# A change to a kernel

A Trainium2 kernel in raw Bass. Each change is traced through the code before it is run; then its result is given, and at the end why.

## The inputs

From the reference program:

~~~python
kernel_name = 'mk_gnn_resnorm_d4_gnn_r64_e3e996'
~~~

The reference program's inputs, by name, type and shape:

~~~text
x: float32 [100000, 16]
src: int32 [50000]
dst: int32 [50000]
edge_attr_16: float32 [50000, 16]
edge_type_8: int32 [50000]
L0_gnn_W_msg: float32 [16, 256]
L0_gnn_b_msg: float32 [256]
L0_gnn_W_attn: float32 [16, 256]
L0_gnn_b_attn: float32 [256]
L1_gnn_W_tp: float32 [16, 16, 16]
L1_gnn_weight: float32 [16, 16]
L1_gnn_bias: float32 [16]
L2_gnn_eps1: float32 []
L2_gnn_w1a: float32 [16, 16]
L2_gnn_b1a: float32 [16]
L2_gnn_w1b: float32 [16, 16]
L2_gnn_b1b: float32 [16]
L2_gnn_eps2: float32 []
L2_gnn_w2a: float32 [16, 16]
L2_gnn_b2a: float32 [16]
L2_gnn_w2b: float32 [16, 16]
L2_gnn_b2b: float32 [16]
L3_gnn_edge_emb: float32 [8, 256]
L3_gnn_w_ih: float32 [48, 16]
L3_gnn_w_hh: float32 [48, 16]
L3_gnn_b_ih: float32 [48]
L3_gnn_b_hh: float32 [48]
~~~

## The kernel

This version passes the check below. Parts that the changes do not touch are left out, as marked.

~~~python
from contextlib import ExitStack
import concourse.bass as bass
from concourse import mybir
FP32 = mybir.dt.float32
BF16 = mybir.dt.bfloat16
I32 = mybir.dt.int32
FP16 = mybir.dt.float16
ALU = mybir.AluOpType
ACT = mybir.ActivationFunctionType
AX = mybir.AxisListType.X
P = 128
F = 16
N_NODES = 100000
N_EDGES = 50000
TYPES = 8
# ... lines 16 to 19 left out
PACK = P // F
PACKS = SLOTS // PACK
W = SLOTS * F
ET = 512
TILES = -(-N_EDGES // ET)
EP = TILES * ET
SUB = ET // P
CH = 2
PARTS = 3
GJ = 7
G = GJ * P
# ... lines 31 to 51 left out
C_ID, C_TRI, C_BLK, C_TRASH, C_IOTA, C_SELO = 0, 128, 128 + G, 136 + G, 136 + G + GJ, 144 + G + GJ
C_N = C_SELO + F
# ... lines 54 to 57 left out
def build_program(nc, x, ef, wlog, repcon, src_t, dst_t, next_t, src_row, dst_row, prev_row, type_row, first_row,
# ... lines 59 to 61 left out
    with ctx:
        def sb(name, shape, dt=FP32):
            return ctx.enter_context(nc.sbuf_tensor(name, shape, dt))
        def sem(name):
            return ctx.enter_context(nc.semaphore(name))
        def pair(name):
            return [sem(name + "0"), sem(name + "1")]
# ... lines 69 to 76 left out
        cst = sb("cst", [P, C_N])
        prm = sb("prm", [P, A_N])
        repsel = sb("repsel", [PARTS * F, CH * P], BF16)
        identb = sb("identb", [P, P], BF16)
# ... lines 81 to 87 stand in the diff
        acc = arena[:, 0:(BLOCKS + 1) * P]
        x1s = acc
        prm16 = arena[0:F, 0:F + F * P]
        repf = arena[0:PARTS * F, 3 * UNIT:3 * UNIT + CH * P]
        node_of = arena[:, 4 * UNIT:5 * UNIT]
        unit = [arena[:, k * UNIT:(k + 1) * UNIT] for k in range(N_UNITS - 2)]
        spare = [arena[:, k * UNIT:(k + 1) * UNIT] for k in range(N_ACC, N_UNITS)]
        spare += [extra[:, k * UNIT:(k + 1) * UNIT] for k in range(8)]
# ... lines 96 to 98 left out
        early = arena[:, 6 * UNIT:12 * UNIT]
# ... lines 100 to 113 left out
        picks = sb("picks", [1, SLOT_GROUPS, SG + 1], I32)
        relp = sb("relp", [P, SN])
        relj = sb("relj", [P, SN])
# ... lines 117 to 123 stand in the diff
        xg = sb("xg", [P, 2 * SUB, F])
# ... lines 125 to 134 stand in the diff
        qq = longs[8]
        by_half = lambda t: t.rearrange("p (h e) -> p h e", h=CH)
        body = lambda t: by_half(t)[:, :, 1:ET + 1]
        lead = lambda t: by_half(t)[:, :, 0:1]
        final = lambda t: by_half(t)[:, :, ET:ET + 1]
        at_mx = (N_UNITS - 2) * UNIT
        mx = [arena[:, at_mx + b * (UNIT + 2):at_mx + (b + 1) * (UNIT + 2)].rearrange("p (h e) -> p h e", h=CH)
# ... lines 142 to 152 left out
        ain = [sb(f"ain{b}", [P, W]) for b in range(2)]
        yout = [sb(f"yout{b}", [P, W]) for b in range(2)]
# ... lines 155 to 160 left out
        bdg = [sb(f"bdg{k}", [P, 4 * P]) for k in range(2)]
        bgate = sb("bgate", [P, 4, F])
        flat = lambda t: t.rearrange("p a b -> p (a b)")
# ... lines 164 to 169 stand in the diff
        red = [extra[:, COLS * F + b * SG * F:COLS * F + (b + 1) * SG * F] for b in range(2)]
        turned_oneh, xblk = ([spare[2 * k + b] for b in range(2)] for k in range(2))
        masked = spare[4]
        rel_row = [spare[5 + b][:, 0:UNIT // 2].bitcast(BF16) for b in range(2)]
        dy = extra[:, 0:COLS * F].rearrange("p (t f) -> p t f", f=F)
        jmask = sb("jmask", [P, SLOT_GROUPS * SG * PACK], BF16)
        io_8 = sb("io_8", [P, P])
        tmask = [sb(f"tmask{b}", [P, SG, TYPES]) for b in range(2)]
        oneh, placed, zt = ([spare[2 * k + b] for b in range(2)] for k in range(3))
        ztT = [spare[6], extra[:, COLS * F:COLS * F + UNIT]]
        sq = tile_of(0)
        sq_first = extra[:, 7 * UNIT:7 * UNIT + W]
        rin = [edge_in[:, b * 2 * ET:b * 2 * ET + W] for b in range(2)]
# ... lines 183 to 185 left out
        gate_set = [extra[:, 0:4 * UNIT], arena[:, (N_ACC + 1) * UNIT:(N_ACC + 5) * UNIT]]
        gates = [[t[:, a * UNIT:a * UNIT + W] for a in range(4)] for t in gate_set]
# ... lines 188 to 190 left out
        raw, pool_prod = ([spare[a][:, 0:512], spare[a][:, 512:1024], spare[8][:, 512 * k:512 * (k + 1)]]
                          for k, a in enumerate((6, 7)))
        ps = [ctx.enter_context(nc.psum_tensor(f"ps{k}", [P, 1024], FP32)) for k in range(4)]
# ... lines 194 to 199 stand in the diff
        k_same, k_far, k_m, k_idx = (sem(n) for n in ("k_same", "k_far", "k_m", "k_idx"))
        tables_out, next_in = sem("tables_out"), sem("next_in")
# ... lines 202 to 210 stand in the diff
        ft_ps, ft_sb = sem("ft_ps"), sem("ft_sb")
        ft_scattered = pair("ft_scattered")
        sum_in, rel_in, added = pair("sum_in"), pair("rel_in"), [sem(f"added{k}") for k in range(TABLES)]
        y_zero, blk_done, turned_done, expand_ps, masked_done, red_done, y_done_all = (
            sem(n) for n in ("y_zero", "blk_done", "turned_done", "expand_ps", "masked_done", "red_done", "y_done_all"))
        first_in, row_made, counted, v_shift, v_ones, v_n, v_t, v_b, v_idx = (
            sem(n) for n in ("first_in", "row_made", "counted", "v_shift", "v_ones", "v_n", "v_t", "v_b", "v_idx"))
        v_rows, v_rel, v_cast, v_turned, v_off, slots_done, offs_in, src_in, type_in = (
            sem(n) for n in ("v_rows", "v_rel", "v_cast", "v_turned", "v_off", "slots_done", "offs_in",
                             "src_in", "type_in"))
        d_gathered = [sem(f"d_gathered{q}") for q in range(QUEUE)]
        picked, tiles_ready, io_done, mask_done, y_copied = (
            sem(n) for n in ("picked", "tiles_ready", "io_done", "mask_done", "y_copied"))
        oneh_done, placed_done, slot_ps, acc_done = (
            sem(n) for n in ("oneh_done", "placed_done", "slot_ps", "acc_done"))
        kcf_done, eq_done, kdf_done, kmd_done, sidx_done, comb_ps, comb_sb = (
            sem(n) for n in ("kcf_done", "eq_done", "kdf_done", "kmd_done", "sidx_done", "comb_ps", "comb_sb"))
        tmask_done, zt_done, ztT_ps, ztT_sb, ym_ps, msg_done = (
            sem(n) for n in ("tmask_done", "zt_done", "ztT_ps", "ztT_sb", "ym_ps", "msg_done"))
# ... lines 230 to 236 left out
        w_mean, x1_folded, x1b_out = sem("w_mean"), sem("x1_folded"), pair("x1b_out")
        node_in, late_in, stored = pair("node_in"), pair("late_in"), pair("stored")
        v_done, s_own, s_xm, s_sq, s_ln, s_sd, y_done = (
            sem(n) for n in ("v_done", "s_own", "s_xm", "s_sq", "s_ln", "s_sd", "y_done"))
        b_tps, b_tsb, b_ps, b_pool, b_z = (
            sem(n) for n in ("b_tps", "b_tsb", "b_ps", "b_pool", "b_z"))
        b_read = [sem(f"b_read{k}") for k in range(4)]
        g_y, g_tps, g_tsb, g_hps, g_hsb, g_ops, g_o = (
            sem(n) for n in ("g_y", "g_tps", "g_tsb", "g_hps", "g_hsb", "g_ops", "g_o"))
        l_max, l_zc, l_ex, l_se, l_ln, l_t = (sem(n) for n in ("l_max", "l_zc", "l_ex", "l_se", "l_ln", "l_t"))
        u_tps, u_tsb, u_ps, u_g, u_sig, u_rh, u_in, u_n, u_zx, u_zd = (
            sem(n) for n in ("u_tps", "u_tsb", "u_ps", "u_g", "u_sig", "u_rh", "u_in", "u_n", "u_zx", "u_zd"))
        def static(i):
            return isinstance(i, int)
        def inside(i, c, n):
            return not static(i) or 0 <= 2 * i + c < n
        def later(i, c, least=0):
            return not static(i) or 2 * i + c >= least
# ... lines 255 to 270 left out
        def nth(i, c):
            return i + c // 2
# ... lines 273 to 308 left out
        def x1_of(i, c):
            return x1s[:, bass.ds((2 * i + c) * W, W)]
        def multiply(eng, o, products, x_tile, g, k):
            s0 = g * PACK + 2 * k
            return eng.tensor_tensor(o.rearrange("p (s w u) -> p s w u", s=2, u=F),
                                     products.rearrange("p (s w u) -> p s w u", s=2, u=F),
# ... lines 315 to 320 stand in the diff
        node_store = [None, x2_t, h_t, x3_t, out]
        loads_before = [sum(len(n) for n in node_loads[:k]) * NODE_HALF for k in range(NODE_PHASES + 1)]
        def node_count(ph, i, c):
            return NODE_TILES * ph + 2 * i + c
        def acc_of(i, c):
            return acc[:, bass.ds((2 * i + c) * W, W)]
        def wait_sums(eng, k):
            eng.wait_ge(acc_done, (ACC_ZEROS + SG * SLOT_GROUPS) * (k + 1))
        def wait_late(eng, ph, i, c):
            eng.wait_ge(late_in[c % 2], 16 * nth(i, c) + 16 * (NODE_HALF * max(ph - 2, 0) + 1))
        def wait_loaded(eng, ph, i, c):
            eng.wait_ge(node_in[c % 2], 16 * loads_before[ph] + 16 * len(node_loads[ph]) * (nth(i, c) + 1))
        @block.sync
        def _(sp):
            def wait(sem_, value):
                sp.wait_ge(sem_, value)
                if not static(value):
                    sp.nop(nofuse=True)
            sp.dma_start(srci[:, :], src_t).then_inc(src_in, 16)
            sp.dma_start(ka, dst_row.rearrange("(p c) -> p c", p=P)).then_inc(keys_in, 16)
            sp.dma_start(kb, prev_row.rearrange("(p c) -> p c", p=P)).then_inc(keys_in, 16)
            sp.dma_start(vrow, first_row.rearrange("(a n) -> a n", a=1).broadcast_to((P, COLS))).then_inc(first_in, 16)
            sp.dma_start(kdst, dst_t).then_inc(next_in, 16)
            sp.dma_start(knext, next_t).then_inc(next_in, 16)
# ... lines 345 to 351 stand in the diff
                sp.dma_start(growt[0:TILES, q * P:(q + 1) * P].bitcast(I32),
                             type_row.rearrange("(q t e) -> q t e", q=SQ, e=P)[q]).then_inc(type_in, 16)
            wait(zero_made, 2)
            wait(k_far, 1)
            sp.dma_start(far_row[0:EP].rearrange("(p c) -> p c", p=P), kt).then_inc(tables_out, 16)
            sp.dma_start(far_row[EP:EP + 1].rearrange("(a n) -> a n", a=1), zero[0:1, 0:1]).then_inc(tables_out, 16)
            wait(row_made, 1)
            sp.dma_start(slot_rows, sl_row[:, :]).then_inc(tables_out, 16)
            wait(tables_out, 48)
            sp.dma_start(offs[:, :], slot_rows.rearrange("(b a) p -> b (a p)", b=1)).then_inc(offs_in, 16)
            wait(v_cast, 4)
            sp.dma_start(rel_t.rearrange("(q p) e -> p q e", p=P), rel_b.rearrange("p (q e) -> p q e", q=SQ)
                         ).then_inc(tables_out, 16)
            def load_step(i, c):
# ... lines 366 to 374 stand in the diff
                    for t in range(3 * c, min(3 * c + 3, NODE_TILES)):
                        sp.dma_start(rows(ft_t, 0, t), tiled(zero[:, :])).then_inc(ft_zero, 16)
                if not static(i) and c == 0:
                    for k in range(TABLES):
                        sp.dma_start(sums[k][bass.ds((i - LOOP_FROM // 2) * CLEAR_ROWS, CLEAR_ROWS), :]
                                     .rearrange("(p k) f -> p (k f)", p=P), zero[:, 0:CLEAR_SLOTS * F]
                                     ).then_inc(sums_zero, 16)
            softmax_steps(sp, load_step)
            def gin_stage(ph):
                def load(t):
                    if t < NODE_TILES:
                        for buf, table in node_loads[ph]:
                            sp.dma_start(tiled(buf[t % 2][:, :]), rows(table, 0, t)).then_inc(node_in[t % 2], 16)
                def load_late(t):
                    if ph in late_loads and t < NODE_TILES:
                        buf, table = late_loads[ph]
                        sp.dma_start(tiled(buf[t % 2][:, :]), rows(table, 0, t)).then_inc(late_in[t % 2], 16)
# ... lines 392 to 395 left out
                for t in range(NODE_TILES + 2):
                    if t + 2 < NODE_TILES:
                        wait(g_y, NODE_TILES * (ph - 2) + t + 1)
# ... lines 399 to 402 left out
                    if ph in late_loads and n + 2 < NODE_TILES:
                        wait(l_t, n + 1)
                        load_late(n + 2)
                    wait(y_done, node_count(ph, 0, n) + 1)
                    sp.dma_start(rows(node_store[ph], 0, n), tiled(yout[n % 2][:, :])).then_inc(stored[n % 2], 16)
                for b in range(2):
                    wait(stored[b], 16 * NODE_HALF * ph)
            def node_stage(ph):
                def load_one(i, c, buf, table, done):
                    sp.dma_start(tiled(buf[c][:, :]), rows(table, i, c)).then_inc(done[c], 16)
# ... lines 413 to 449 left out
            def first_norm_and_sum_by_source(key_t, key_row):
# ... lines 451 to 455 left out
                def load_keys(i, c):
# ... lines 457 to 461 left out
                    cols = bass.ds((2 * i + c) * GJ, GJ)
# ... lines 463 to 498 left out
            def sum_by_destination(k):
                for g in range(TILE_GROUPS):
                    n = TILE_GROUPS * k + g
                    wait(d_gathered[n % QUEUE], 16 * SG * (n // QUEUE + 1))
                    sp.nop(nofuse=True).then_inc(tiles_ready, 1)
            for b in range(2):
                wait(ft_scattered[b], 16 * SUB * TILES // 2)
            first_norm_and_sum_by_source(src_t, src_row)
            for k in range(TABLES):
                wait(added[k], 16 * landed(k, 0, GROUPS))
            for b in range(2):
                wait(x1b_out[b], 16 * NODE_HALF)
# ... lines 511 to 515 left out
        def _(pool):
# ... lines 517 to 519 left out
            def row_gathers():
                pool.wait_ge(v_idx, 1)
                for q in range(SQ):
                    pool.indirect_dma_start(grow[:, q * P:(q + 1) * P].bitcast(I32), None,
                                            dst_row.rearrange("(t e) -> t e", e=P),
                                            bass.IndirectOffsetOnAxis(ap=sl_ti[:, q:q + 1], axis=0)
                                            ).then_inc(v_rows, 16)
            def step(i, c):
                if inside(i, c - 5, TILES):
                    b = (c - 5) % 2
                    if not later(i, c - 5, 1):
                        pool.wait_ge(ft_zero, 16 * NODE_TILES)
                    pool.wait_ge(ft_sb, 2 * i + c - 5 + 1)
                    pool.wait_ge(fidx_made, 2 * i + c - 5 + 1)
                    pool.nop(nofuse=True)
# ... lines 535 to 542 stand in the diff
                pool.wait_ge(xidx_made, nth(i, c) + 1)
                if later(i, c, 2):
                    pool.wait_ge(split_done, 2 * nth(i, c) - 1)
                pool.nop(nofuse=True)
                for k in range(2 * SUB):
                    pool.indirect_dma_start(xg[:, k, :], None, x,
                                            bass.IndirectOffsetOnAxis(ap=xidx[:, k:k + 1], axis=0)
                                            ).then_inc(x_gathered, 16)
            gather(0, 0)
            row_gathers()
            gather(0, 2)
# ... lines 554 to 556 left out
            def first_adds(n):
                _, at = nc.values_load_multi_w_load_instructions(
# ... lines 559 to 608 left out
            def gin_second(t):
# ... lines 610 to 616 left out
                pool.tensor_tensor(vvs[b], zcs[b], ain[b][:, :], ALU.add).then_inc(l_t, 1)
                pool.wait_ge(l_t, t + 1)
                pool.wait_ge(l_ln, t + 1)
                pool.tensor_tensor(by_slot, by_slot, st[:, 5, :].unsqueeze(2).broadcast_to((P, SLOTS, F)),
                                   ALU.subtract).then_inc(v_done, 1)
# ... lines 622 to 630 left out
            for n in range(POOL_FROM, SLOT_GROUPS):
# ... lines 632 to 634 left out
                pool.tensor_tensor(
                    placed[b].rearrange("p (s j f) -> p s j f", s=SG, f=F),
                    jmask[:, n * SG * PACK:(n + 1) * SG * PACK].rearrange("p (s j) -> p s j", s=SG)
                    .unsqueeze(3).broadcast_to((P, SG, PACK, F)),
                    y_last[b].rearrange("p (s f) -> p s f", s=SG).unsqueeze(2).broadcast_to((P, SG, PACK, F)),
                    ALU.mult).then_inc(placed_done, 1)
        @block.scalar
        def _(act):
            def step(i, c):
                b = c % 2
                n = 2 * i + c
                if inside(i, c, TILES):
# ... lines 647 to 656 stand in the diff
                    act.wait_ge(num_done, n - 1)
                    act.activation(lead(qq), final(num[b]), ACT.Copy).then_inc(q_first, 1)
                if inside(i, c - 4, TILES):
                    act.wait_ge(ft_ps, 2 * i + c - 4 + 1)
                    if later(i, c - 4, 2):
                        act.wait_ge(ft_scattered[b], 16 * SUB * nth(i, c - 4))
                    act.activation(fts[b][:, :], ps[3][:, 512:512 + SUB * F], ACT.Copy).then_inc(ft_sb, 1)
                    act.activation(fidx[b][:, :], ko[:, bass.ds((2 * i + c - 4) * SUB, SUB)],
                                   ACT.Copy).then_inc(fidx_made, 1)
                if c % 2 == 0:
                    copy_xidx(i, c + 4)
                if inside(i, c - 2, TILES):
                    act.wait_ge(den_done, 2 * i + c - 2 + 1)
# ... lines 670 to 682 stand in the diff
                        act.wait_ge(num_done, n - 1)
                    act.activation(body(uu[b]), ww[:, :, :], ACT.Relu, scale=-1.0).then_inc(r_done, 1)
                    act.activation(body(dd[b]), ww[:, :, :], ACT.Relu).then_inc(r_done, 1)
                    act.wait_ge(r_done, 2 * n + 1)
# ... lines 687 to 692 stand in the diff
                act.wait_ge(x_gathered, 32 * SUB * (nth(i, c) + 1))
                if later(i, c, 1):
                    act.wait_ge(xT_ps, 2 * i + c)
                act.activation(x_part(0), xg[:, :, :], ACT.Copy).then_inc(x_cast, 1)
            def copy_xidx(i, c):
                if not inside(i, c, TILES):
                    return
                if later(i, c, 2):
                    act.wait_ge(x_gathered, 32 * SUB * nth(i, c))
                act.activation(xidx[:, :], srci[:, bass.ds((2 * i + c) * SUB, 2 * SUB)], ACT.Copy).then_inc(xidx_made, 1)
            def copy_xT(i, c):
# ... lines 704 to 718 stand in the diff
                n = node_count(ph, i, c)
                act.wait_ge(s_xm, n + 1)
                act.activation(sq[:, :] if ph else sq_first, xm[:, :], ACT.Square).then_inc(s_sq, 1)
# ... lines 722 to 726 left out
                act.activation(st[:, 2, :], st[:, 1, :], ACT.Ln, bias=eps_col[:, :], scale=1.0 / F).then_inc(s_ln, 1)
                act.wait_ge(s_ln, n + 1)
                act.activation(st[:, 3, :], st[:, 2, :], ACT.Exp, scale=-0.5).then_inc(s_sd, 1)
            def sum_by_source():
                def block_offsets(i, c):
                    _, at = nc.values_load_multi_w_load_instructions(
                        offs[0:1, bass.ds((2 * i + c) * SG, SG)], engines=[mybir.EngineType.Activation], min_val=0,
                        max_val=BLOCKS * P,
                        skip_runtime_bounds_check_because="the offsets are clipped where they are made")
# ... lines 736 to 774 left out
            def sum_by_destination(k):
# ... lines 776 to 801 left out
                def pick(i, c):
                    b = c % 2
                    n = 2 * i + c
                    _, at = nc.values_load_multi_w_load_instructions(
# ... lines 806 to 904 left out
            def gin_factor(t):
# ... lines 906 to 909 left out
                act.activation(st[:, 2, :], st[:, 1, :], ACT.Ln, bias=eps_col[:, :], scale=1.0 / F).then_inc(s_ln, 1)
                act.wait_ge(s_ln, n + 1)
                act.activation(st[:, 3, :], st[:, 2, :], ACT.Exp, scale=-0.5).then_inc(s_sd, 1)
# ... lines 913 to 929 left out
            def gru_turned(i, c):
                if not inside(i, c, NODE_TILES):
# ... lines 932 to 934 left out
                if later(i, c, 1):
                    act.wait_ge(u_ps, PACKS * n)
                act.activation(mT, ps[0][:, 0:W], ACT.Copy).then_inc(u_tsb, 1)
                act.activation(yT, ps[1][:, 0:W], ACT.Copy).then_inc(u_tsb, 1)
            gru_turned(0, 0)
            gru_turned(0, 1)
# ... lines 941 to 947 stand in the diff
                                 start=True, stop=True)
            last.then_inc(w_tp, 1)
            pe.wait_ge(v_off, 3)
            pe.transpose(ps[3][0:3 * SQ, 512:512 + P], sl_tab[:, :], ident).then_inc(v_turned, 1)
            def turn_slots():
                pe.wait_ge(v_cast, 3)
                pe.wait_ge(row_made, 1)
                for q in range(SQ):
                    pe.transpose(ps[1][:, q * P:(q + 1) * P], relp_s[:, q * P:(q + 1) * P], ident)
                    pe.transpose(ps[1][:, 512 + q * P:512 + (q + 1) * P], relj_s[:, q * P:(q + 1) * P], ident)
                    last = pe.transpose(ps[3][:, 512 + q * TILES:512 + (q + 1) * TILES],
                                        type_s[0:TILES, q * P:(q + 1) * P], ident[0:TILES, 0:TILES])
                last.then_inc(v_turned, 1)
            def step(i, c):
                b = c % 2
                n = 2 * i + c
                if inside(i, c - 4, TILES):
                    pe.wait_ge(rat_done, n - 3)
                    if later(i, c - 4, 1):
                        pe.wait_ge(ft_sb, n - 4)
                    for k in range(SUB):
                        for h in range(CH):
# ... lines 970 to 997 stand in the diff
                n = 2 * i + c
                pe.wait_ge(split_done, 2 * (nth(i, c) + 1))
                if later(i, c, 1):
                    pe.wait_ge(xT_sb, n)
                for k in range(SUB):
                    last = pe.matmul(ps[3][0:PARTS * F, k * P:(k + 1) * P],
                                     high(xq[:, c % 2 * SUB + k, :, :].rearrange("p a f -> p (a f)")), identb[:, :],
# ... lines 1005 to 1011 stand in the diff
                    body(i, 0)
                    body(i, 1)
# ... lines 1014 to 1181 left out
        def _(dve):
            def split(i, c):
                if not inside(i, c, TILES):
                    return
                n = nth(i, c)
                rest = lambda a: xq[:, :, a, :]
                dve.wait_ge(x_cast, n + 1)
                dve.tensor_tensor(rest(1), xg[:, :, :], x_part(0), ALU.subtract).then_inc(split_done, 1)
                dve.wait_ge(split_done, 2 * n + 1)
                dve.tensor_tensor(rest(2), rest(1), x_part(1), ALU.subtract).then_inc(split_done, 1)
# ... lines 1192 to 1197 left out
            dve.tensor_scalar(kt, kd, -1.0, -FAR, ALU.add, ALU.mult).then_inc(k_far, 1)
# ... lines 1199 to 1213 left out
            dve.tensor_tensor(sl_b[:, :], sl_s[:, :], sl_t[:, :], ALU.subtract).then_inc(v_b, 1)
            dve.wait_ge(v_b, 1)
            dve.tensor_scalar(sl_base[:, :], sl_b[:, :], float(BLOCKS), float(BLOCK), ALU.min, ALU.mult).then_inc(v_b, 1)
            dve.tensor_scalar(sl_tab[:, 0:SQ], sl_b[:, :], float(BLOCKS), float(P), ALU.min, ALU.mult).then_inc(v_off, 1)
            dve.tensor_scalar(sl_tab[:, SQ:2 * SQ], sl_t[:, :], float(F), None, ALU.mult).then_inc(v_off, 1)
# ... lines 1219 to 1224 left out
            dve.tensor_tensor(kend, kdst, knext, ALU.is_equal).then_inc(k_same, 1)
            dve.tensor_tensor(kt2, kspare, kdst, ALU.subtract).then_inc(k_same, 1)
            dve.wait_ge(k_same, 3)
# ... lines 1228 to 1237 stand in the diff
                dve.memset(mx[b][:, :, :], FAR).then_inc(first_made, 1)
            w_out = prm16[:, 0:F]
            dve.tensor_reduce(w_sum[0:F, 0:1], w_out, AX, ALU.add).then_inc(w_mean, 1)
            dve.wait_ge(w_mean, 1)
            dve.scalar_tensor_tensor(w_out, w_sum[0:F, 0:1].broadcast_to((F, F)), -1.0 / F, w_out,
                                     ALU.mult, ALU.add).then_inc(casts, 1)
# ... lines 1244 to 1246 left out
            dve.scalar_tensor_tensor(b_tp, w_sum[:, 1:2].broadcast_to((P, F)), -1.0 / F, b_tp,
                                     ALU.mult, ALU.add).then_inc(w_mean, 1)
            split(0, 0)
            dve.wait_ge(v_turned, 1)
            dve.tensor_copy(sl_row[:, :], ps[3][0:3 * SQ, 512:512 + P]).then_inc(row_made, 1)
            blk = cst[:, C_BLK:C_BLK + PACK]
            bmask = blk.unsqueeze(2).broadcast_to((P, PACK, F))
            for k, a in enumerate((A_W1A, A_W1B, A_W2A, A_W2B)):
                dve.tensor_tensor(bd[k][:, :].rearrange("p (j f) -> p j f", f=F),
                                  prm[:, a:a + F].unsqueeze(1).broadcast_to((P, PACK, F)), bmask,
                                  ALU.mult).then_inc(w_bias, 1)
            for k, a, cols in ((0, A_WIH, (0, 1, 2, None)), (1, A_WHH, (0, 1, None, 2))):
                for q, g in enumerate(cols):
# ... lines 1260 to 1262 left out
                    else:
                        dve.tensor_tensor(o.rearrange("p (j f) -> p j f", f=F),
                                          prm[:, a + g * F:a + (g + 1) * F].unsqueeze(1).broadcast_to((P, PACK, F)),
                                          bmask, ALU.mult).then_inc(w_bias, 1)
# ... lines 1267 to 1275 left out
            for j in range(PACK):
                o = wbk[j // 4][:, (j % 4) * 256:(j % 4 + 1) * 256]
                dve.tensor_scalar(o.rearrange("p (w u) -> p w u", u=F),
                                  ps[0][:, 0:256].rearrange("p (u w) -> p w u", u=F), blk[:, j:j + 1], None,
                                  ALU.mult).then_inc(w_made, 1)
            dve.wait_ge(v_b, 2)
            dve.wait_ge(v_rows, 16 * SQ)
            for q in range(SQ):
                at = slice(q * P, (q + 1) * P)
                dve.tensor_scalar(gint[:, at].bitcast(I32), grow[:, at].bitcast(I32), sl_base[:, q:q + 1], None,
                                  ALU.subtract).then_inc(v_rel, 1)
            dve.wait_ge(v_rel, SQ)
            dve.tensor_scalar(gj.bitcast(I32), gint.bitcast(I32), PACK - 1, None, ALU.bitwise_and).then_inc(v_rel, 1)
            dve.wait_ge(v_rel, SQ + 1)
            dve.tensor_copy(relj_s, gj.bitcast(I32)).then_inc(v_cast, 1)
            dve.tensor_tensor(relp_s, gint.bitcast(I32), gj.bitcast(I32), ALU.subtract).then_inc(v_cast, 1)
            dve.wait_ge(v_cast, 3)
            dve.tensor_scalar(rel_b, relp_s, 1.0 / PACK, None, ALU.mult).then_inc(v_cast, 1)
# ... lines 1294 to 1298 left out
            dve.tensor_copy(relp[:, :], ps[1][:, 0:SN]).then_inc(slots_done, 1)
            dve.tensor_copy(relj[:, :], ps[1][:, 512:512 + SN]).then_inc(slots_done, 1)
            dve.tensor_copy(typ[:, :], ps[3][:, 512:512 + COLS]).then_inc(slots_done, 1)
            dve.wait_ge(v_cast, 4)
            for t in (uu[0], qq, dd[0], dd[1]):
                dve.memset(lead(t), 0.0).then_inc(first_made, 1)
            dve.wait_ge(first_made, 6)
            dve.wait_ge(w_bias, WEIGHTS_MADE)
            dve.wait_ge(tables_out, 64)
# ... lines 1308 to 1324 stand in the diff
                    last.then_inc(m_done, 1)
                    dve.wait_ge(m_done, n + 1)
# ... lines 1327 to 1341 stand in the diff
                    dve.tensor_tensor_scan(den[o], dd[o], uu[o], 0.0, ALU.mult, ALU.add).then_inc(den_done, 1)
                    dve.wait_ge(q_done, m + 1)
                    if later(i, c - 1, 1):
                        dve.wait_ge(q_first, m)
                    dve.tensor_tensor_scan(num[o], dd[o], qq, 0.0, ALU.mult, ALU.add).then_inc(num_done, 1)
                if inside(i, c - 2, TILES):
                    m = n - 2
                    dve.wait_ge(inv_done, m + 1)
                    if later(i, c - 2, 2):
# ... lines 1351 to 1356 stand in the diff
                    body(i, 0)
                    body(i, 1)
            slots = lambda t: t.rearrange("p (k f) -> p k f", f=F)
            over = lambda t: t.unsqueeze(2).broadcast_to((P, SLOTS, F))
            def wait_yout(ph, i, c):
                if ph > 1 or later(i, c, 2):
                    dve.wait_ge(stored[c], i * 16 + 16 * NODE_HALF * (ph - 1))
            def norm(ph, n_norm, i, c, v, between=()):
# ... lines 1365 to 1368 left out
                dve.scalar_tensor_tensor(slots(xm[:, :]), over(st[:, 0, :]), -1.0 / F, slots(v),
                                         ALU.mult, ALU.add).then_inc(s_xm, 1)
                scale(ph, n_norm, i, c, between, 1)
            def scale(ph, n_norm, i, c, between, owned):
# ... lines 1373 to 1382 left out
                made = yout[c][:, :] if ph else x1s[:, bass.ds((2 * i + c) * W, W)]
                dve.tensor_tensor(slots(made), slots(xm[:, :]), over(st[:, 3, :]),
                                  ALU.mult).then_inc(y_done, 1)
            def sum_by_source():
                tri = cst[:, C_TRI + G - P:C_TRI + G]
                def turned_one_hot(i, c):
# ... lines 1389 to 1391 left out
                    dve.wait_ge(rel_in[b], 16 * (nth(i, c) + 1))
# ... lines 1393 to 1417 left out
                def expand(i, c):
# ... lines 1419 to 1426 left out
                    _, at = nc.values_load_multi_w_load_instructions(
# ... lines 1428 to 1435 left out
                def keys(i, c):
# ... lines 1437 to 1440 left out
                    dve.wait_ge(sum_in[b], 32 * (nth(i, c) + 1))
# ... lines 1442 to 1450 left out
                    dve.tensor_tensor(kdf[:, :], cst[:, C_TRASH:C_TRASH + GJ], kcf[b][:, :],
                                      ALU.subtract).then_inc(kdf_done, 1)
                    dve.wait_ge(eq_done, n + 1)
                    dve.wait_ge(kdf_done, n + 1)
                    dve.scalar_tensor_tensor(kmd[:, :], cnt[b][:, :], 1.5, kdf[:, :], ALU.is_gt,
                                             ALU.mult).then_inc(kmd_done, 1)
# ... lines 1457 to 1461 left out
                def fold(t):
# ... lines 1463 to 1468 left out
                    dve.scalar_tensor_tensor(slots(xin[b][:, :]), over(x1_sum), -1.0 / F, x1_tile,
                                             ALU.mult, ALU.add).then_inc(x1_folded, 1)
                    dve.wait_ge(x1_folded, 3 * t + 2)
                    dve.tensor_tensor(slots(xin[b][:, :]), slots(xin[b][:, :]),
                                      bias_p.unsqueeze(1).broadcast_to((P, SLOTS, F)), ALU.add).then_inc(x1_folded, 1)
                def step(i, c):
                    expand(i, c + AHEAD)
                    keys(i, c + 1)
# ... lines 1477 to 1482 stand in the diff
                dve.wait_ge(y_zero, 2)
                dve.wait_ge(mask_done, 1)
                expanded = 0
                for t in range(NODE_TILES):
                    wait_loaded(dve, 0, t // 2, t % 2)
                    dve.tensor_tensor(vv[:, :], xin[t % 2][:, :], ain[t % 2][:, :], ALU.add).then_inc(v_done, 1)
# ... lines 1489 to 1499 left out
            def sum_by_destination(k):
# ... lines 1501 to 1539 left out
                def collect(i, c):
                    _, at = nc.values_load_multi_w_load_instructions(
# ... lines 1542 to 1782 left out
~~~

## The check

Each version is built for the chip and then run in the instruction-level simulator with its race detector on. The run must end, and the outputs must be finite and agree with the reference within bounds. A version can fail by a data race, a semaphore race, a deadlock, NaN or inf, wrong values, a read of memory that it has not written, or a refusal by the build. The simulator fills memory that was never written with NaN and refuses most reads of bytes that still belong to an earlier tile.

## Change 1, to the kernel above

~~~diff
--- before.py
+++ after.py
@@ -81,7 +81,6 @@
         ident = cst[:, C_ID:C_ID + P]
         selo = cst[:, C_SELO:C_SELO + F]
         zero = sb("zero", [P, W])
-        wl = sb("wl", [F + 1, 2 * CH * P])
         UNIT, N_UNITS, N_ACC = 1024, 20, -(-(BLOCKS + 1) * P // 1024)
         arena = sb("arena", [P, N_UNITS * UNIT + 4])
         extra = sb("extra", [P, 8 * UNIT])
@@ -117,7 +116,7 @@
         typ = sb("typ", [P, COLS])
         srci = sb("srci", [P, COLS], I32)
         edge_in = sb("edge_in", [P, 4 * ET])
-        eft = [edge_in[0:F + 1, b * ET:(b + 1) * ET] for b in range(2)]
+        eft = [edge_in[:, b * ET:(b + 1) * ET] for b in range(2)]
         far = [edge_in[:, (2 + b) * ET:(3 + b) * ET] for b in range(2)]
         xidx = sb("xidx", [P, 2 * SUB], I32)
         fidx = [sb(f"fidx{b}", [P, SUB], I32) for b in range(2)]
@@ -125,10 +124,11 @@
         xq = sb("xq", [P, 2 * SUB, PARTS, F])
         high = lambda t: t.bitcast(BF16)[:, 1::2]
         x_part = lambda a: xq[:, :, a, :].bitcast(BF16)[:, :, 1::2]
-        xT = sb("xT", [PARTS * F, ET], BF16)
         halves = [u.rearrange("p (h e) -> p h e", h=CH) for u in unit]
-        hS, ww, lnd, inv = halves[0:4]
-        e1, rat = halves[4:6], halves[6:8]
+        _, ww, lnd, _ = halves[0:4]
+        outer, rat = [unit[0], unit[4]], halves[6:8]
+        bias_raw = arena[0:PARTS * F, 13 * UNIT:13 * UNIT + 2 * CH * P]
+        bias_rest = [unit[5][0:PARTS * F, k * 512:(k + 1) * 512] for k in range(2)]
         LONG = CH * (ET + 1)
         longs = [arena[:, 8 * UNIT + k * LONG:8 * UNIT + (k + 1) * LONG] for k in range(9)]
         uu, dd, den, num = (longs[2 * k:2 * k + 2] for k in range(4))
@@ -164,6 +164,8 @@
         tile_of = lambda k: spare[k][:, 0:W]
         x1b = [tile_of(9), tile_of(10)]
         w_sum = sb("w_sum", [P, 2])
+        xT = [t[0:PARTS * F, 0:ET // 2].bitcast(BF16) for t in ain]
+        wl, bias_high = yout[0][:, 0:2 * CH * P], yout[1][0:PARTS * F, 0:CH * P].bitcast(BF16)
         krow = [t[:, 0:G].bitcast(I32) for t in ain]
         eqm = [t[:, 0:G] for t in yout]
         y_sum = extra[:, 0:COLS * F]
@@ -194,6 +196,7 @@
         ysl = [ps[3][:, 512 * b:512 * b + P] for b in range(2)]
         msg, io_p = ps[1][:, 0:P], ps[1][:, 512:512 + P]
         x1_sum, bias_p = ps[2][:, 0:SLOTS], ps[2][:, 512:512 + F]
+        inv = ps[2][:, :].rearrange("p (h e) -> p h e", h=CH)
         block = ctx.enter_context(nc.Block())
         cst_in, keys_in, zero_made, first_made = (sem(n) for n in ("cst_in", "keys_in", "zero_made", "first_made"))
         ft_zero, sums_zero = sem("ft_zero"), sem("sums_zero")
@@ -202,9 +205,9 @@
         w_tp, w_made, w_bias = sem("w_tp"), sem("w_made"), sem("w_bias")
         main_in = pair("main_in")
         fidx_made, xidx_made, x_gathered = sem("fidx_made"), sem("xidx_made"), sem("x_gathered")
-        xT_ps, xT_sb, h_ps, h_sb, wa_ps, wm_ps = (sem(n) for n in ("xT_ps", "xT_sb", "h_ps", "h_sb", "wa_ps", "wm_ps"))
-        e2_done, m_first, m_done, e1_done, w_done, r_done, p_first, q_first = (
-            sem(n) for n in ("e2_done", "m_first", "m_done", "e1_done", "w_done", "r_done", "p_first", "q_first"))
+        xT_ps, xT_sb, h_ps, e2_ps, e1_ps, bias_w = (sem(n) for n in ("xT_ps", "xT_sb", "h_ps", "e2_ps", "e1_ps", "bias_w"))
+        outer_done, m_first, m_done, w_done, r_done, p_first, q_first = (
+            sem(n) for n in ("outer_done", "m_first", "m_done", "w_done", "r_done", "p_first", "q_first"))
         p_done, c_done, q_done, den_done, num_done, ln_done, inv_done, rat_done = (
             sem(n) for n in ("p_done", "c_done", "q_done", "den_done", "num_done", "ln_done", "inv_done", "rat_done"))
         x_cast, split_done, casts = sem("x_cast"), sem("split_done"), sem("casts")
@@ -315,6 +318,7 @@
                                      x_tile.rearrange("p (k f) -> p k f", f=F)[:, s0:s0 + 2, :].unsqueeze(2)
                                      .broadcast_to((P, 2, F, F)), ALU.mult)
         NODE_PHASES = 5
+        CONSTANTS = 16 * (5 + PACK + 1)
         node_loads = [[(xin, x), (ain, ft_t)], [(xin, sums[0]), (ain, sums[1]), (rin, sums[2])], [(xin, x2_t)],
                       [(xin, h_t)], [(ain, x3_t)]]
         late_loads = {3: (ain, x2_t), 4: (xin, x3_t)}
@@ -345,7 +349,9 @@
             sp.dma_start(cst[:, :], const).then_inc(cst_in, 16)
             sp.dma_start(prm[:, :], par).then_inc(cst_in, 16)
             sp.dma_start(prm16, par16).then_inc(cst_in, 16)
-            sp.dma_start(wl[:, :], wlog).then_inc(cst_in, 16)
+            for j in range(PACK):
+                sp.dma_start(wl[j * F:(j + 1) * F, :], wlog[0:F, :]).then_inc(cst_in, 16)
+            sp.dma_start(bias_raw, wlog[F:F + 1, :].broadcast_to((PARTS * F, 2 * CH * P))).then_inc(cst_in, 16)
             sp.dma_start(repf, repcon).then_inc(cst_in, 16)
             sp.dma_start(node_of, block_node).then_inc(cst_in, 16)
             for q in range(SQ):
@@ -366,9 +372,10 @@
                 if inside(i, c, TILES):
                     b = c % 2
                     if later(i, c, 2):
-                        wait(wm_ps, 2 * i + c - 1)
+                        wait(outer_done, 2 * i + c - 1)
                         wait(m_done, 2 * i + c - 1)
-                    sp.dma_start(eft[b][:, :], ef[:, bass.ds((2 * i + c) * ET, ET)]).then_inc(main_in[b], 16)
+                    sp.dma_start(eft[b], ef[0:F, bass.ds((2 * i + c) * ET, ET)]
+                                 .unsqueeze(0).broadcast_to((PACK, F, ET))).then_inc(main_in[b], 16)
                     sp.dma_start(far[b][:, :], far_row[bass.ds((2 * i + c) * ET + 1, ET)]
                                  .rearrange("(a n) -> a n", a=1).broadcast_to((P, ET))).then_inc(main_in[b], 16)
                 if static(i):
@@ -535,8 +542,8 @@
                     for k in range(SUB):
                         pool.indirect_dma_start(ft_t, bass.IndirectOffsetOnAxis(ap=fidx[b][:, k:k + 1], axis=0),
                                                 fts[b][:, k * F:(k + 1) * F], None).then_inc(ft_scattered[b], 16)
-                if c % 2:
-                    gather(i, c + 3)
+                if c % 2 == 0:
+                    gather(i, c + 4)
             def gather(i, c):
                 if not inside(i, c, TILES):
                     return
@@ -647,10 +654,6 @@
                     if later(i, c, 1):
                         act.wait_ge(m_done, n)
                         act.activation(mx[b][:, :, 0:1], mx[1 - b][:, :, ET:ET + 1], ACT.Copy).then_inc(m_first, 1)
-                    act.wait_ge(h_ps, n + 1)
-                    if later(i, c, 1):
-                        act.wait_ge(e1_done, n)
-                    act.activation(flat(hS), ps[2][:, :], ACT.Copy).then_inc(h_sb, 1)
                 if inside(i, c - 1, TILES) and later(i, c - 1, 1):
                     act.wait_ge(den_done, n - 1)
                     act.activation(lead(uu[1 - b]), final(den[b]), ACT.Copy).then_inc(p_first, 1)
@@ -670,13 +673,6 @@
                     if later(i, c - 2, 1):
                         act.wait_ge(inv_done, 2 * i + c - 2)
                     act.activation(lnd[:, :, :], body(den[b]), ACT.Ln).then_inc(ln_done, 1)
-                    act.wait_ge(ln_done, 2 * i + c - 2 + 1)
-                    if later(i, c - 2, 1):
-                        act.wait_ge(rat_done, 2 * i + c - 2)
-                    act.activation(inv[:, :, :], lnd[:, :, :], ACT.Exp, scale=-1.0).then_inc(inv_done, 1)
-                copy_xT(i, c + 1)
-                if c % 2 == 0:
-                    cast_x(i, c + 2)
                 if inside(i, c, TILES):
                     act.wait_ge(w_done, n + 1)
                     if later(i, c, 2):
@@ -687,6 +683,15 @@
                     act.activation(body(uu[b]), body(uu[b]), ACT.Exp, scale=-1.0).then_inc(p_done, 1)
                     act.wait_ge(r_done, 2 * n + 2)
                     act.activation(body(dd[b]), body(dd[b]), ACT.Exp, scale=-1.0).then_inc(c_done, 1)
+                if inside(i, c - 2, TILES):
+                    act.wait_ge(ln_done, 2 * i + c - 2 + 1)
+                    if later(i, c - 2, 1):
+                        act.wait_ge(rat_done, 2 * i + c - 2)
+                    act.wait_ge(outer_done, 2 * i + c + 2 if inside(i, c + 1, TILES) else TILES)
+                    act.activation(inv, lnd[:, :, :], ACT.Exp, scale=-1.0).then_inc(inv_done, 1)
+                if c % 2:
+                    cast_x(i, c + 3)
+                copy_xT(i, c + 2)
             def cast_x(i, c):
                 if not inside(i, c, TILES):
                     return
@@ -704,15 +709,17 @@
                 if not inside(i, c, TILES):
                     return
                 act.wait_ge(xT_ps, 2 * i + c + 1)
-                if later(i, c, 1):
-                    act.wait_ge(h_ps, 2 * i + c)
-                act.activation(xT[:, :], ps[3][0:PARTS * F, 0:ET], ACT.Copy).then_inc(xT_sb, 1)
+                if later(i, c, 2):
+                    act.wait_ge(e1_ps, 2 * i + c - 1)
+                act.activation(xT[c % 2][:, :], ps[3][0:PARTS * F, 0:ET], ACT.Copy).then_inc(xT_sb, 1)
             act.preload_act_table_set("natural_log_exp_and_others")
             act.wait_ge(src_in, 16)
             copy_xidx(0, 0)
             copy_xidx(0, 2)
             cast_x(0, 0)
             copy_xT(0, 0)
+            copy_xT(0, 1)
+            cast_x(0, 2)
             act.wait_ge(k_idx, 1)
             softmax_steps(act, step)
             def norm(ph, i, c, between=None):
@@ -941,7 +948,7 @@
             node_steps(act, gru)
         @block.tensor
         def _(pe):
-            pe.wait_ge(cst_in, 96)
+            pe.wait_ge(cst_in, CONSTANTS)
             pe.wait_ge(casts, 4)
             for u in range(F):
                 last = pe.matmul(ps[0][:, u * F:(u + 1) * F], prm16[:, F + u * P:F + (u + 1) * P], prm16[:, 0:F],
@@ -970,28 +977,48 @@
                             last = pe.matmul(ps[3][:, 512 + k * F:512 + (k + 1) * F],
                                              rat[b][:, h, k * P:(k + 1) * P], selo, start=h == 0, stop=h == CH - 1)
                     last.then_inc(ft_ps, 1)
+                replicate(i, c + 1)
+                transpose(i, c + 2)
+                scores(i, c + 1)
                 if inside(i, c, TILES):
-                    pe.wait_ge(xT_sb, n + 1)
                     if later(i, c, 1):
-                        pe.wait_ge(h_sb, n)
-                    for h in range(CH):
-                        last = pe.matmul(ps[2][:, h * ET:(h + 1) * ET], repsel[:, h * P:(h + 1) * P], xT[:, :],
-                                         start=True, stop=True)
-                    last.then_inc(h_ps, 1)
-                    pe.wait_ge(main_in[b], 32 * (nth(i, c) + 1))
-                    for k, used, made in ((0, w_done, wa_ps), (1, e1_done, wm_ps)):
-                        if later(i, c, 1):
-                            pe.wait_ge(used, n)
-                        elif k == 0:
-                            pe.wait_ge(w_made, TYPES)
-                        else:
-                            pe.wait_ge(slots_done, 3)
-                        for h in range(CH):
-                            last = pe.matmul(ps[k][:, h * ET:(h + 1) * ET],
-                                             wl[:, (k * CH + h) * P:(k * CH + h + 1) * P], eft[b][:, :],
-                                             start=True, stop=True)
-                        last.then_inc(made, 1)
-                transpose(i, c + 1)
+                        pe.wait_ge(q_done, n)
+                    else:
+                        pe.wait_ge(slots_done, 3)
+                    products(1, b).then_inc(e1_ps, 1)
+            def products(k, b):
+                for h in range(CH):
+                    o = ps[k][:, h * ET:(h + 1) * ET]
+                    cols = slice((k * CH + h) * P, (k * CH + h + 1) * P)
+                    pe.matmul(o, wl[:, cols], outer[b][:, h * ET:(h + 1) * ET], start=True, stop=False)
+                    pe.matmul(o, bias_high[:, cols], xT[b][:, :], start=False, stop=False)
+                    for r in range(2):
+                        last = pe.matmul(o, high(bias_rest[r])[:, cols], xT[b][:, :], start=False, stop=r == 1)
+                return last
+            def replicate(i, c):
+                if not inside(i, c, TILES):
+                    return
+                n = 2 * i + c
+                pe.wait_ge(xT_sb, n + 1)
+                if later(i, c, 1):
+                    pe.wait_ge(outer_done, n)
+                if later(i, c, 4):
+                    pe.wait_ge(rat_done, n - 3)
+                for h in range(CH):
+                    last = pe.matmul(ps[2][:, h * ET:(h + 1) * ET], repsel[:, h * P:(h + 1) * P], xT[c % 2][:, :],
+                                     start=True, stop=True)
+                last.then_inc(h_ps, 1)
+            def scores(i, c):
+                if not inside(i, c, TILES):
+                    return
+                n = 2 * i + c
+                pe.wait_ge(outer_done, n + 1)
+                if later(i, c, 1):
+                    pe.wait_ge(w_done, n)
+                else:
+                    pe.wait_ge(w_made, TYPES)
+                    pe.wait_ge(bias_w, 5)
+                products(0, c % 2).then_inc(e2_ps, 1)
             def transpose(i, c):
                 if not inside(i, c, TILES):
                     return
@@ -1005,7 +1032,10 @@
                                      start=True, stop=True)
                 last.then_inc(xT_ps, 1)
             transpose(0, 0)
+            transpose(0, 1)
             turn_slots()
+            replicate(0, 0)
+            scores(0, 0)
             softmax_steps(pe, step)
             def both(body):
                 with pe.Fori(0, NODE_HALF) as i:
@@ -1228,10 +1258,22 @@
             dve.tensor_tensor(kt2, kt2, kend, ALU.mult).then_inc(k_m, 1)
             dve.wait_ge(k_m, 1)
             dve.tensor_tensor(ko, kt2, kdst, ALU.add).then_inc(k_idx, 1)
-            dve.wait_ge(cst_in, 96)
+            dve.wait_ge(cst_in, CONSTANTS)
             dve.tensor_copy(io_8[:, :], node_of[:, 0:P]).then_inc(casts, 1)
             dve.tensor_copy(repsel[:, :], repf).then_inc(casts, 1)
             dve.tensor_copy(identb[:, :], ident).then_inc(casts, 1)
+            by_kind = lambda t: t.rearrange("p (k c) -> p k c", k=2)
+            dve.tensor_tensor(by_kind(bias_raw), by_kind(bias_raw),
+                              repf.unsqueeze(1).broadcast_to((PARTS * F, 2, CH * P)), ALU.mult).then_inc(bias_w, 1)
+            dve.wait_ge(bias_w, 1)
+            dve.tensor_copy(bias_high[:, :], bias_raw).then_inc(bias_w, 1)
+            dve.wait_ge(bias_w, 2)
+            dve.tensor_tensor(bias_rest[0], bias_raw, bias_high[:, :], ALU.subtract).then_inc(bias_w, 1)
+            dve.wait_ge(bias_w, 3)
+            dve.tensor_tensor(bias_rest[1], bias_rest[0], high(bias_rest[0]), ALU.subtract).then_inc(bias_w, 1)
+            by_row = wl[:, :].rearrange("p (a j f) -> p a j f", a=2 * CH, j=PACK)
+            dve.tensor_tensor(by_row, by_row, cst[:, C_BLK:C_BLK + PACK].unsqueeze(1).unsqueeze(3)
+                              .broadcast_to((P, 2 * CH, PACK, F)), ALU.mult).then_inc(bias_w, 1)
             dve.wait_ge(type_in, 16 * SQ)
             dve.tensor_copy(type_s[0:TILES, :], growt[0:TILES, :].bitcast(I32)).then_inc(v_cast, 1)
             for b in range(2):
@@ -1308,17 +1350,14 @@
             def step(i, c):
                 n = 2 * i + c
                 b = c % 2
-                e2p = ps[0][:, :].rearrange("p (h e) -> p h e", h=CH)
-                if c % 2:
-                    split(i, c + 1)
+                e2p, e1p = (ps[k][:, :].rearrange("p (h e) -> p h e", h=CH) for k in range(2))
+                if c % 2 == 0:
+                    split(i, c + 2)
                 if inside(i, c, TILES):
-                    dve.wait_ge(h_sb, n + 1)
-                    dve.wait_ge(wa_ps, n + 1)
-                    dve.tensor_tensor(ps[0][:, :], ps[0][:, :], flat(hS), ALU.mult).then_inc(e2_done, 1)
+                    dve.wait_ge(e2_ps, n + 1)
                     dve.wait_ge(main_in[b], 32 * (nth(i, c) + 1))
                     if later(i, c, 1):
                         dve.wait_ge(m_first, n)
-                    dve.wait_ge(e2_done, n + 1)
                     for h in range(CH):
                         last = dve.tensor_tensor_scan(mx[b][:, h, 1:ET + 1], ps[0][:, h * ET:(h + 1) * ET], far[b][:, :],
                                                       mx[b][:, h, 0:1], ALU.max, ALU.add)
@@ -1327,15 +1366,15 @@
                     if later(i, c, 1):
                         dve.wait_ge(r_done, 2 * n)
                     dve.tensor_tensor(ww[:, :, :], e2p, mx[b][:, :, 0:ET], ALU.subtract).then_inc(w_done, 1)
-                    dve.wait_ge(wm_ps, n + 1)
-                    dve.tensor_tensor(flat(e1[b]), ps[1][:, :], flat(hS), ALU.mult).then_inc(e1_done, 1)
+                make_outer(i, c + 1)
                 if inside(i, c - 1, TILES):
                     m = n - 1
                     o = 1 - b
                     dve.wait_ge(p_done, m + 1)
                     if later(i, c - 1, 1):
                         dve.wait_ge(num_done, m)
-                    dve.scalar_tensor_tensor(body(qq), body(uu[o]), 1.0, e1[o], ALU.mult, ALU.mult).then_inc(q_done, 1)
+                    dve.wait_ge(e1_ps, m + 1)
+                    dve.scalar_tensor_tensor(body(qq), body(uu[o]), 1.0, e1p, ALU.mult, ALU.mult).then_inc(q_done, 1)
                     dve.wait_ge(c_done, m + 1)
                     if later(i, c - 1, 1):
                         dve.wait_ge(p_first, m)
@@ -1351,6 +1390,19 @@
                         dve.wait_ge(ft_ps, m - 1)
                     dve.wait_ge(num_done, m + 1)
                     dve.scalar_tensor_tensor(rat[b], body(num[b]), 1.0, inv, ALU.mult, ALU.mult).then_inc(rat_done, 1)
+            def make_outer(i, c):
+                if not inside(i, c, TILES):
+                    return
+                b = c % 2
+                n = 2 * i + c
+                dve.wait_ge(h_ps, n + 1)
+                dve.wait_ge(main_in[b], 32 * (nth(i, c) + 1))
+                if later(i, c, 2):
+                    dve.wait_ge(e1_ps, n - 1)
+                dve.tensor_tensor(outer[b].rearrange("p (h e) -> p h e", h=CH),
+                                  ps[2][:, :].rearrange("p (h e) -> p h e", h=CH),
+                                  eft[b].unsqueeze(1).broadcast_to((P, CH, ET)), ALU.mult).then_inc(outer_done, 1)
+            make_outer(0, 0)
             softmax_steps(dve, step)
             def both(body):
                 with dve.Fori(0, NODE_HALF) as i:
@@ -1477,6 +1529,7 @@
                     for t in folded_in(i, c):
                         fold(t)
                 dve.wait_ge(w_mean, 3)
+                dve.wait_ge(rat_done, TILES)
                 dve.tensor_copy(bias_p, prm[:, A_BTP:A_BTP + F]).then_inc(w_mean, 1)
                 dve.wait_ge(w_mean, 4)
                 turned_one_hot(0, 0)
~~~

### Trace

1. Hunks in order.
- `wl` loses its own buffer. `eft` grows to 128 partitions.
- `xT` becomes two views of `ain`; `wl` and `bias_high` become views of `yout`. `outer` takes units 0 and 4, `bias_rest` unit 5, `bias_raw` arena columns 13312 to 13823. `inv` moves to both banks of `ps[2]`.
- Semaphores: `e2_ps`, `e1_ps`, `outer_done` and `bias_w` replace `wa_ps`, `wm_ps`, `h_sb`, `e1_done` and `e2_done`. `CONSTANTS` is added.
- SP: eight `wl` loads, a broadcast `bias_raw` load, and a replicated `ef` load behind `outer_done`.
- Pool: the gather moves from odd to even steps.
- ACT: the `hS` copy goes; `inv`, `cast_x` and `copy_xT` move to the end of the step.
- PE: `replicate`, `scores` and `products`. DVE: bias preparation, `make_outer`, `q` reading PSUM, and a `rat_done` wait.

2. Constants. `cst_in` receives const, par, par16, eight `wl`, `bias_raw`, `repf` and `node_of`: 14 DMAs, 224. `16 * (5 + 8 + 1)` is 224, the full count, so both printed waits cover every load. Whether a left-out line waits for 96 cannot be seen.

3. Is the algebra unchanged? Partition j*16+f of `eft` holds `ef[f]`, and `wl` row j*16+f holds `wlog[f]`, masked so that only column group j survives. `ps[2]` holds x replicated per (h, p). The sum over the 16 rows of block j gives x times the edge weight, provided the channel is constant inside a block of 16 partitions. The contents of `repcon` are not printed; `C_BLK`, used with `(j f)` layouts, fits this. The bias row times `repf`, contracted with the three parts of `xT`, gives bias times x. `bias_high` is rounded, `bias_rest[0]` is the remainder, and `bias_rest[1]` is what `high(bias_rest[0])` misses, so three bf16 terms keep the precision. Reading rest 0 through `high` truncates exactly as its subtraction assumed.

4. Legality. `products` opens each bank with `start=True` and continues with `start=False`; the output is 512 fp32, one bank. The bf16 pairs match: `bias_high` is [48,512] and `xT` is [48,512]. DVE reads one PSUM input each in `make_outer`, `q` and `rat`, within the Trainium skill's PSUM rule of at most one. `by_row` is (128,4,8,16), the same rank as `multiply`. ACT writes `inv` as fp32, legal in PSUM. The `ef` DMA has a source of (8,16,512) and a destination of (128,512): 65536 elements each, partition order j then f. Whether the builder wants equal shapes is not shown; this stays a residual risk.

5. Preparation order on DVE. The mask of `bias_raw` raises `bias_w` to 1, then wait 1, copy, wait 2, rest 0, wait 3, rest 1, `by_row` to 5. Every dependent read has its wait. PE waits `bias_w` 5 before the first `products`; later ones follow it in PE order. `bias_raw` overlaps the end of `longs[4]` and the start of `longs[5]`, which are `den`, first written by DVE scans much later. The lead memsets touch `longs` 0, 2, 3 and 8 only. Left-out views of the arena cannot be checked.

6. Prologue, is there a cycle? PE transposes tile 0 after `split_done` 2. ACT has done `copy_xidx(0,0)`, `copy_xidx(0,2)` after `x_gathered` 128, and `cast_x(0,0)`, so `copy_xT(0,0)` gives `xT_sb` 1. PE transposes tile 1, and ACT copies it. `cast_x(0,2)` needs `x_gathered` 256 and `xT_ps` 2; Pool's `gather(0,2)` needs `xidx_made` 2 and `split_done` 1, already due. DVE continues independently to `slots_done` and `make_outer(0,0)`, which takes `h_ps` 1 from `replicate(0,0)`. `scores(0,0)` then has `outer_done` 1, `w_made` 8 and `bias_w` 5. No cycle in the printed lines.

7. Step 0. DVE `split(0,2)` has `x_cast` 2; scores 0 were issued, so `w_done` reaches 1. PE `replicate` tile 1 has `xT_sb` 2 and `outer_done` 1; DVE makes outer 1, `outer_done` 2; `scores` tile 1 then runs. `products(1, 0)` waits `slots_done` 3, so the slot data has left `ps[1]`.

8. Does `inv` in `ps[2]` collide with the replication? At ACT step 2, `inv` of tile 0 waits `outer_done` 4, so h of tile 3 has been consumed. `replicate` of tile 4 (PE step 3) waits `rat_done` 1, so `inv` 0 has been read. At step 50, `inv` 48 waits `outer_done` 52 (tiles 0 to 51) and `replicate` 52 waits `rat_done` 49 (tile 48). `inv` 49 also waits `rat_done` 49. The three engines alternate strictly on both banks.

9. Can that alternation hang? At step n, DVE runs `make_outer(n+1)` before `rat` of n-2. The outer needs `h_ps` n+2, from PE step n, which needs `rat_done` n-2, from DVE step n-1. It also needs `e1_ps` n from PE step n-1, whose `q_done` n-1 comes from DVE step n-1. ACT's `inv` then gets `outer_done` n+2. At n=96 the wait is 98; from n=97 the expression gives `TILES`, 98. `outer_done` reaches 98 at DVE step 96, so the tail completes.

10. `xT` reuse. `copy_xT` of tile n+2 waits `e1_ps` n+1, so tile n's last reader is finished; `scores` and `replicate` of that tile came earlier on PE, and matmuls complete in order per the Trainium skill's TensorE page. ACT needs `e1_ps` n+1 from PE step n, which needs `q_done` n, which needs `p_done` n from ACT step n-1. No cycle.

11. `xq` and `xg`. ACT step 2i+1 casts the pair at tile 2i+4 after `xT_ps` 2i+4, when tiles up to 2i+3 are transposed. DVE splits it at step 2i+2; PE transposes its first tile in that step. Pool gathers pair i+2 after `split_done` 2i+3, when the only readers of `xg` for pair i+1 are done. The furthest lookahead is still 4 tiles.

12. `ps[0]`, `ps[1]`, `outer`, `eft`. `scores` n+1 waits `w_done` n+1; `products(1)` of n waits `q_done` n; DVE waits `e1_ps` m+1 before `q`. `make_outer` n waits `e1_ps` n-1, freeing the buffer of n-2. SP reloads tile t after `outer_done` t-1 and `m_done` t-1, so both DVE waits on `main_in[b]` for tile t-2 have passed and no foreign increment can meet them.

13. `den` reuse: DVE waits `p_first` m, raised at ACT step m+1 after `ln` of tile m-2 at step m; the Trainium skill calls ACT strict FIFO. `ln` kept its place before the `p`/`c` exponentials, so this still holds.

14. After the softmax, SP loads `ain` only after `ft_scattered` for all tiles, which follows `ft_sb`, `ft_ps`, `rat_done`, `q_done` and `e1_ps`. `yout` is next written by DVE key work, behind DVE's own `e1_ps` 98. `bias_p` in `ps[2]` waits `rat_done` 98.

15. Forecast. No printed line yields a race, cycle or unwritten read. The riskiest new access is `inv` in `ps[2]`, closed by `act.wait_ge(outer_done, ...)` together with `pe.wait_ge(rat_done, n - 3)`. What remains is the `ef` broadcast shape and left-out arena or `cst_in` users. A pass is expected.

Verdict before the run: it passes the check (chance of passing: 77 in 100).

### Result

The version passed the check. It also gave the right result on a Trainium2 chip.

## Why change 1 passed

A near version failed with a data race:

~~~text
RaceCondition: Single-core race (core 0)
WRITE(ps2) without proper synchronization with prior op READ(ps2) which is DVE instruction #963, but this WRITE is only synchronized with DVE instructions through #962.
Prior Instruction I-22350 : DVE TensorScalarPtr wait:S[num_done]>=98 out=[dt.float32@arena_set+7168:[[20484, 128], [1, 1024]]] in=[dt.float32@arena_set+15375:[[20484, 128], [513, 2], [1, 512]], 1, dt.float32@ps2_set:[[1024, 128], [1, 1024]]] op0=AluOpType.mult reverse0=False op1=AluOpType.mult reverse1=False apply_transpose=False is_tensor_scalar_addr=False is_scalar_tensor_tensor=True is_tensor_tensor_scan=False negate_second_output=False  update:S[rat_done]++1
[cut]
~~~

From that version to this one:

~~~diff
--- before.py
+++ after.py
@@ -1530,4 +1530,5 @@
                         fold(t)
                 dve.wait_ge(w_mean, 3)
+                dve.wait_ge(rat_done, TILES)
                 dve.tensor_copy(bias_p, prm[:, A_BTP:A_BTP + F]).then_inc(w_mean, 1)
                 dve.wait_ge(w_mean, 4)
~~~

The easiest place to break was the end of the softmax. The change turns `ps[2]` into `inv`, so the last DVE reader of that PSUM tensor is `dve.scalar_tensor_tensor(rat[b], body(num[b]), 1.0, inv, ...)`. `bias_p` lies in the same tensor, `ps[2][:, 512:512 + F]`, and DVE soon writes it.

The near version lacks only `dve.wait_ge(rat_done, TILES)`. Its message names the read as #963 (I-22350): it waits `num_done` 98, reads all 1024 columns of ps2 and writes `arena` from 7168, which is `rat[1]` for tile 97. The writer is not named; likely it is the `tensor_copy` to `bias_p`. `w_mean` 3 says nothing about that read. With the wait, all 98 `rat` reads are complete first.

With that writer, the message and the one-line repair give the deciding rule: the check does not take a DVE write as ordered behind an earlier DVE read by queue position alone. The Trainium skill's VectorE page gives the same-engine hazard for a read after a write and does not measure this direction.

Before the change the last softmax read of `ps[2]` was ACT's copy to `hS`, and `dve.wait_ge(h_sb, n + 1)` covered it.

Inside the loop, `act.wait_ge(outer_done, ...)`, DVE's `inv_done` wait and `pe.wait_ge(rat_done, n - 3)` alternate the users of both banks.

The trace in hindsight. Step 14 decided it for the near version's fault: it named `bias_p` and `rat_done` 98, though in one clause without the DVE reader. Steps 8 and 9 closed the loop itself, and their counts recompute.

Step 6 is false in "DVE continues independently to `slots_done`": the printed DVE code waits for `v_turned` 1 from PE and `v_rows` from Pool on the way. No cycle follows from that.

The result settles step 4's doubt about the `ef` shapes, and the left-out `cst_in` and arena users of steps 2, 5 and 15 for this check. Step 3 rested on the unprinted contents of `repcon`. The trace did not test `outer` against `prm16` in unit 0 or `node_of` in unit 4. The near version on a chip: not run.

To carry over. When a change moves a loop's intermediate into a PSUM tensor that later code reuses, find the new last reader and check that a wait or an explicit drain orders the next writer after that reader, even when both are on DVE.
